# A change to a kernel

A Trainium2 kernel in Tile for eight cores. Each change is traced through the code before it is run; then its result is given, and at the end why.

## The inputs

From the reference program:

~~~python
kernel_name = 'mk_sandwich_d1_jaxref_r4_2ba063'
~~~

The reference program's inputs, by name, type and shape, before any split over the cores:

~~~text
L0_attn_x: bfloat16 [16, 512, 256]
L0_attn_wq: bfloat16 [256, 256]
L0_attn_w_down: bfloat16 [256, 128]
L0_attn_wk_up: bfloat16 [128, 256]
L0_attn_wv_up: bfloat16 [128, 256]
L0_attn_wo: bfloat16 [256, 256]
L0_ffn_w1_w: bfloat16 [1024, 256]
L0_ffn_w1_s: bfloat16 [1024]
L0_ffn_w2_w: bfloat16 [1024, 256]
L0_ffn_w2_s: bfloat16 [1024]
L0_ffn_h1_w: bfloat16 [1024, 1024]
L0_ffn_h1_s: bfloat16 [1024]
L0_ffn_h2_w: bfloat16 [1024, 1024]
L0_ffn_h2_s: bfloat16 [1024]
L0_ffn_w3_w: bfloat16 [256, 1024]
L0_ffn_w3_s: bfloat16 [256]
~~~

## The kernel

This version passes the check below.

~~~python
import numpy as np
import ml_dtypes
from concourse import mybir
import concourse.bass as bass
from concourse.masks import make_identity
AF = mybir.ActivationFunctionType
ALU = mybir.AluOpType
BF = mybir.dt.bfloat16
F32 = mybir.dt.float32
EPS = 1e-5
SYNC = mybir.DependencyInfo(mybir.DependencyClass.Sync, mybir.DependencyReason.DATA)
NOSYNC = mybir.DependencyInfo(mybir.DependencyClass.NoSync, mybir.DependencyReason.DATA)
def input_shard_spec():
    return {"L0_attn_x": (("core_a", "core_b", "hbm"), None, None)}
def rope_tables():
    inv = 1.0 / 10000.0 ** (np.arange(0, 16, 2, dtype=np.float32) / 16)
    ang = np.outer(np.arange(512, dtype=np.float32), inv)
    f = np.arange(128)
    cos = np.cos(ang)[:, (f % 16) // 2].T
    sin = np.sin(ang)[:, (f % 16) // 2].T * np.where(f % 2 == 0, -1.0, 1.0)[:, None]
    return np.stack([cos, sin], axis=1).astype(np.float32).astype(ml_dtypes.bfloat16)
def kernel(tc, ins, outs):
    nc = tc.nc
    out = outs[0]
    from contextlib import ExitStack
    with ExitStack() as st:
        cst = st.enter_context(tc.tile_pool(name="cst", bufs=1))
        wk = st.enter_context(tc.tile_pool(name="wk", bufs=2))
        psS = st.enter_context(tc.tile_pool(name="psS", bufs=1, space=bass.MemoryType.PSUM))
        psO = st.enter_context(tc.tile_pool(name="psO", bufs=1, space=bass.MemoryType.PSUM))
        psM = st.enter_context(tc.tile_pool(name="psM", bufs=3, space=bass.MemoryType.PSUM))
        def mm(name="mm"):
            return psM.tile([128, 512], F32, name=name, tag="mm")
        ident = cst.tile([128, 128], BF, name="ident")
        make_identity(nc, ident[:])
        mhalf = cst.tile([128, 4], F32, name="mhalf")
        nc.vector.memset(mhalf[:], -0.5)
        epst = cst.tile([128, 1], F32, name="epst")
        nc.vector.memset(epst[:], EPS)
        onesp = cst.tile([128, 8, 32], BF, name="onesp")
        nc.vector.memset(onesp[:], 0.0)
        for r in range(8):
            nc.vector.memset(onesp[:, r, r:32:8], 1.0)
        mL = cst.tile([128, 128], BF, name="mL")
        nc.vector.memset(mL[:, 0:64], 0.0)
        nc.vector.memset(mL[:, 64:128], 1.0)
        wz = cst.tile([128, 512], BF, name="wz")
        nc.gpsimd.memset(wz[:], 0.0)
        mR = cst.tile([128, 64], BF, name="mR")
        nc.vector.memset(mR[:], -1e30)
        vp = [cst.tile([128, 4, 16, 32], BF, name=f"vp{b}") for b in range(2)]
        for b in range(2):
            nc.vector.memset(vp[b][:], 0.0)
        nc.scalar.preload_act_table(AF.Sqrt)
        x = [[cst.tile([128, 2, 256], BF, name=f"x{b}{q}") for q in range(2)] for b in range(2)]
        xin = ins["L0_attn_x"]
        for b in range(2):
            for q in range(2):
                nc.sync.dma_start(out=x[b][q][:], in_=xin[b, 256 * q:256 * q + 256, :].rearrange("(t p) f -> p t f", p=128))
        wd = cst.tile([128, 2, 128], BF, name="wd")
        nc.scalar.dma_start(out=wd[:], in_=ins["L0_attn_w_down"][:, :].rearrange("(c p) o -> p c o", p=128))
        wq = cst.tile([128, 2, 256], BF, name="wq")
        nc.scalar.dma_start(out=wq[:], in_=ins["L0_attn_wq"][:, :].rearrange("(c p) o -> p c o", p=128))
        wku = cst.tile([128, 256], BF, name="wku")
        nc.scalar.dma_start(out=wku[:], in_=ins["L0_attn_wk_up"][:, :])
        rt = cst.tile([128, 2, 512], BF, name="rt")
        rtab = nc.inline_tensor(rope_tables(), name="rope_tab")
        nc.scalar.dma_start(out=rt[:], in_=rtab[:, :, :])
        wvu = cst.tile([128, 256], BF, name="wvu")
        nc.sync.dma_start(out=wvu[:], in_=ins["L0_attn_wv_up"][:, :])
        sel = cst.tile([128, 4, 128], BF, name="sel")
        r_, c_ = np.arange(128)[:, None], np.arange(128)[None, :]
        stab = np.stack([(r_ == 32 * (c_ // 32) + 4 * ((c_ // 16) % 2) + blk) for blk in range(4)], axis=1)
        stab = nc.inline_tensor(stab.astype(np.float32).astype(ml_dtypes.bfloat16), name="sel_tab")
        nc.sync.dma_start(out=sel[:], in_=stab[:, :, :])
        par = cst.tile([128, 2], F32, name="par")
        ptab = nc.inline_tensor(
            np.stack([((np.arange(128) // 16) % 2 == e).astype(np.float32) for e in (0, 1)], axis=1), name="par_tab")
        nc.sync.dma_start(out=par[:], in_=ptab[:, :])
        wo = cst.tile([128, 2, 256], BF, name="wo")
        nc.sync.dma_start(out=wo[:], in_=ins["L0_attn_wo"][:, :].rearrange("(c p) o -> p c o", p=128))
        def bcast(name, n):
            t = cst.tile([128, n], BF, name=name + "_b")
            nc.sync.dma_start(out=t[:], in_=ins[name][:].unsqueeze(0).broadcast_to([128, n]))
            return t
        srow = cst.tile([32, 128], BF, name="srow")
        scol = cst.tile([128, 32], F32, name="scol")
        hs1 = cst.tile([128, 8], F32, name="hs1")
        cs12 = cst.tile([128, 8], F32, name="cs12")
        def scales():
            pt = psM.tile([128, 32], BF, name="pt", tag="mm")
            nc.tensor.transpose(pt[:], srow[:], ident[0:32, 0:32])
            nc.vector.tensor_copy(scol[:], pt[:])
            nc.vector.tensor_scalar(hs1[:], scol[:, 0:8], 0.5, None, op0=ALU.mult)
            nc.vector.tensor_tensor(cs12[:], hs1[:], scol[:, 8:16], op=ALU.mult)
        def loadT(name, ci, o):
            t = cst.tile([128, ci, o], BF, name=name + "T")
            nc.sync.dma_start_transpose(t[:], ins[name][:, :])
            return t
        w1r = loadT("L0_ffn_w1_w", 2, 1024)
        w2r = loadT("L0_ffn_w2_w", 2, 1024)
        for i, nm in enumerate(("w1", "w2", "h1", "h2")):
            nc.sync.dma_start(out=srow[8 * i:8 * i + 8, :], in_=ins[f"L0_ffn_{nm}_s"][:].rearrange("(m p) -> m p", p=128))
        h1T = loadT("L0_ffn_h1_w", 8, 1024)
        s3b = bcast("L0_ffn_w3_s", 256)
        h2T = loadT("L0_ffn_h2_w", 8, 1024)
        w3r = loadT("L0_ffn_w3_w", 8, 256)
        h1s, h2s = scol[:, 16:24], scol[:, 24:32]
        w1T, w2T, w3T = w1r, w2r, w3r
        def fold3(c):
            nc.gpsimd.tensor_tensor(w3T[:, c, :], w3r[:, c, :], s3b[:], op=ALU.mult)
        class Op:
            __slots__ = ("eng", "cost", "fn", "deps", "acq", "rel", "prio", "fin", "seq", "at")
        ops = []
        def op(eng, cost, fn, deps=(), acq=(), rel=(), prio=0, at=0):
            o = Op()
            o.eng, o.cost, o.fn, o.deps, o.acq, o.rel, o.prio, o.fin, o.seq, o.at = eng, cost, fn, list(deps), list(acq), list(rel), prio, None, len(ops), at
            ops.append(o)
            return o
        ACT_BIAS = 400
        POOLS = {"f1": 1, "mm": 3, "S": 1, "po": 1, "P": 3}
        class Clock:
            TICK, BASE = 3413.3, 8500
            def __init__(self):
                self.count, self.streak = {}, {}
            def rate(self, k):
                if k not in self.streak:
                    self.streak[k] = self.streak.get(k - 1, 0) + 1 if self.count.get(k - 1, 0) >= 3060 else 0
                return {0: 0.8333, 1: 0.4167}.get(self.streak[k], 0.5128)
            def run(self, t, ns, commit):
                cols = ns / 0.5137
                a = t + self.BASE
                counts = {}
                while cols > 0:
                    k = int(a // self.TICK)
                    for z in range(max(self.streak, default=k - 1) + 1, k):
                        self.rate(z)
                    r = self.rate(k)
                    room = (k + 1) * self.TICK - a
                    n = min(cols, room / r)
                    if commit:
                        self.count[k] = self.count.get(k, 0) + n
                    cols -= n
                    a += n * r + 1e-3
                return a - self.BASE
        def schedule():
            clock = Clock()
            free = {"PE": 0, "ACT": 0, "DVE": 0, "POOL": 0}
            relt = {p: [] for p in POOLS}
            held = {}
            pending = list(ops)
            done = set()
            while pending:
                cands = {}
                for o in pending:
                    if any(d.fin is None for d in o.deps):
                        continue
                    best = None
                    for e, c in (o.eng if isinstance(o.eng, tuple) else ((o.eng, o.cost),)):
                        t = max(free[e], o.at)
                        for d in o.deps:
                            t = max(t, d.fin + (60 if d.eng == e else 170))
                        z = t + c + (ACT_BIAS if e == "ACT" else 0)
                        if best is None or z < best[0]:
                            best = (z, t, e, c)
                    _, t, eng, cost = best
                    ok = True
                    need = {}
                    for p in o.acq:
                        k = len(relt[p]) + need.get(p, 0)
                        need[p] = need.get(p, 0) + 1
                        if k >= POOLS[p]:
                            r = relt[p][k - POOLS[p]] if k - POOLS[p] < len(relt[p]) else None
                            if r is None:
                                ok = False
                                break
                            t = max(t, r + 170)
                    if ok:
                        cands.setdefault(eng, []).append((t, o, eng, cost))
                assert cands, [(o.eng, o.seq) for o in pending][:5]
                best = None
                for e, l in cands.items():
                    t0 = min(c[0] for c in l)
                    pick = min(((c[1].prio, c[1].seq) + c for c in l if c[0] <= t0 + 80), key=lambda z: z[:3])
                    if best is None or pick[2] < best[0]:
                        best = pick[2:]
                t, o, eng, cost = best
                multi = isinstance(o.eng, tuple)
                o.eng = eng
                o.fin = clock.run(t, cost, True) if eng == "PE" else t + cost
                free[o.eng] = o.fin
                held[o] = []
                for p in o.acq:
                    held[o].append((p, len(relt[p])))
                    relt[p].append(None)
                for r in o.rel:
                    for p, k in held[r]:
                        relt[p][k] = o.fin
                pending.remove(o)
                o.fn(eng) if multi else o.fn()
        def copy_on(e, dst, src):
            nc.scalar.copy(dst, src) if e == "ACT" else nc.vector.tensor_copy(dst, src)
        def cop(act, dve, fn, deps=(), acq=(), rel=(), prio=0):
            return op((("ACT", act), ("DVE", dve)), 0, fn, deps, acq, rel, prio)
        W512 = 263
        def stats_ops(key, srcs, deps, prio, psum=False, pre=None):
            n = len(srcs)
            d = {}
            def f():
                if pre:
                    pre()
                stt = wk.tile([128, n, 6], F32, name="stt", tag=f"stt{n}", bufs=4)
                d["mv"] = wk.tile([128, n, 2], F32, name="mv", tag=f"mv{n}", bufs=4)
                d["rs"] = wk.tile([128, n], F32, name="rs", tag=f"rs{n}", bufs=4)
                for i, s_ in enumerate(srcs):
                    nc.vector.bn_stats(stt[:, i, :], s_())
                for i in range(n):
                    nc.vector.bn_aggr(d["mv"][:, i, :], stt[:, i, :])
                nc.vector.tensor_scalar(d["rs"][:], d["mv"][:, :, 1], EPS, None, op0=ALU.add)
            def g():
                nc.gpsimd.tensor_tensor(d["rs"][:], d["rs"][:], mhalf[:, 0:n], op=ALU.pow)
            o1 = op("DVE", 470 * n + 130, f, deps, prio=prio)
            o2 = op("POOL", 700, g, [o1], prio=prio)
            return d, o2
        def apply_ln(d, i, dst, src):
            nc.vector.tensor_scalar(dst, src, d["mv"][:, i, 0:1], d["rs"][:, i:i + 1], op0=ALU.subtract, op1=ALU.mult)
        wqs = cst.tile([128, 2, 256], BF, name="wqs")
        wkus = cst.tile([128, 256], BF, name="wkus")
        def swapped():
            v = lambda t, i: t.rearrange("p (n two) -> p n two", two=2)[:, :, i]
            for i in range(2):
                for c in range(2):
                    nc.gpsimd.tensor_copy(v(wqs[:, c, :], i), v(wq[:, c, :], 1 - i))
                nc.gpsimd.tensor_copy(v(wkus[:], i), v(wku[:], 1 - i))
        SUBS = [(0, 0), (1, 0), (0, 1), (1, 1)]
        xnT = {s_: cst.tile([128, 2, 256], BF, name=f"xnT{s_[0]}{s_[1]}") for s_ in SUBS}
        qT = {s_: cst.tile([128, 2, 256], BF, name=f"qT{s_[0]}{s_[1]}") for s_ in SUBS}
        kT = {s_: cst.tile([128, 2, 2, 256], BF, name=f"kT{s_[0]}{s_[1]}") for s_ in SUBS}
        latT = {s_: cst.tile([128, 256], BF, name=f"latT{s_[0]}{s_[1]}") for s_ in SUBS}
        x2 = cst.tile([128, 8, 256], F32, name="x2")
        shift = cst.tile([128, 8], F32, name="shift")
        x2T = {s_: cst.tile([128, 2, 256], BF, name=f"x2T{s_[0]}{s_[1]}") for s_ in SUBS}
        def proj(s_, prio, first=False, hold=()):
            b, q = s_
            xs = x[b][q]
            xn = []
            at = {(0, 0): 2700, (1, 0): 3500, (0, 1): 4000, (1, 1): 4500}[s_]
            if first:
                d = {}
                def st():
                    stt = wk.tile([128, 2, 6], F32, name="stt", tag="stt2", bufs=4)
                    d["mv"] = wk.tile([128, 2, 2], F32, name="mv", tag="mv2", bufs=4)
                    d["rs"] = wk.tile([128, 2], F32, name="rs", tag="rs2", bufs=4)
                    for t in range(2):
                        nc.vector.bn_stats(stt[:, t, :], xs[:, t, :])
                    for t in range(2):
                        nc.vector.bn_aggr(d["mv"][:, t, :], stt[:, t, :])
                def sq():
                    nc.scalar.activation(d["rs"][:], d["mv"][:, :, 1], AF.Sqrt, bias=epst[:])
                    nc.scalar.preload_act_table(AF.Exp)
                a0 = op("DVE", 850, st, prio=prio, at=at)
                a1 = op("ACT", 200, sq, [a0], prio=prio)
                pre = lambda: nc.vector.reciprocal(d["rs"][:], d["rs"][:])
            else:
                d, a1 = stats_ops(None, [lambda t=t: xs[:, t, :] for t in range(2)], [op("POOL", 0, lambda: None, hold, prio=prio, at=at)], prio)
                pre = lambda: None
            def ap(eng, t):
                if t == 0:
                    pre()
                xt = wk.tile([128, 256], BF, name="xn", bufs=8)
                (nc.vector if eng == "DVE" else nc.gpsimd).tensor_scalar(xt[:], xs[:, t, :], d["mv"][:, t, 0:1], d["rs"][:, t:t + 1], op0=ALU.subtract, op1=ALU.mult)
                xn.append(xt)
            alt = (("DVE", 330),) if first else (("DVE", 270), ("POOL", 1220))
            a2 = op(alt, 0, lambda eng: ap(eng, 0), [a1], prio=prio)
            a2 = op(alt, 0, lambda eng: ap(eng, 1), [a2], prio=prio)
            T = {}
            def tr():
                T["pt"] = psM.tile([128, 2, 256], BF, name="pt", tag="mm")
                for t in range(2):
                    for c in range(2):
                        nc.tensor.transpose(T["pt"][:, c, 128 * t:128 * t + 128], xn[t][:, 128 * c:128 * c + 128], ident[:])
            a3 = op("PE", 280, tr, [a2], acq=["mm"], prio=prio)
            a4 = cop(480, 340, lambda e: copy_on(e, xnT[s_][:], T["pt"][:]), [a3], rel=[a3], prio=prio)
            xT = xnT[s_]
            def lat():
                T["lat"] = mm()
                for c in range(2):
                    nc.tensor.matmul(T["lat"][:, 0:256], lhsT=wd[:, c, :], rhs=xT[:, c, :], start=(c == 0), stop=(c == 1))
            a5 = op("PE", 270, lat, [a4], acq=["mm"], prio=prio)
            a6 = cop(290, 340, lambda e: copy_on(e, latT[s_][:], T["lat"][:, 0:256]), [a5], rel=[a5], prio=prio)
            def qk(dst_name, Ws, rhs):
                T[dst_name] = []
                for W in Ws:
                    ps = mm()
                    T[dst_name].append(ps)
                    n = len(rhs())
                    for g in range(2):
                        for c, r_ in enumerate(rhs()):
                            lw = W[:, c, 128 * g:128 * g + 128] if n == 2 else W[:, 128 * g:128 * g + 128]
                            nc.tensor.matmul(ps[:, 256 * g:256 * g + 256], lhsT=lw, rhs=r_, start=(c == 0), stop=(c == n - 1))
            def rope_ops(name, dst, g0, n, deps, rel):
                tok = slice(256 * q, 256 * q + 256)
                cosb, sinb = [rt[:, i, tok].unsqueeze(1).broadcast_to([128, n, 256]) for i in range(2)]
                v = lambda t: t[:].rearrange("p (a b) -> p a b", a=2)[:, g0:g0 + n]
                R = {}
                def r1():
                    R["a"] = wk.tile([128, 2, 256], BF, name="ra", bufs=3)
                    nc.vector.tensor_tensor(R["a"][:, 0:n], v(T[name][0]), cosb, op=ALU.mult)
                def r2():
                    R["s"] = wk.tile([128, 2, 256], BF, name="sh", bufs=3)
                    nc.vector.tensor_tensor(R["s"][:, 0:n], v(T[name][1]), sinb, op=ALU.mult)
                def r3(eng):
                    (nc.vector if eng == "DVE" else nc.gpsimd).tensor_tensor(dst()[:, g0:g0 + n], R["a"][:, 0:n], R["s"][:, 0:n], op=ALU.add)
                o1 = op("DVE", 310 * n, r1, deps, prio=prio)
                o2 = op("DVE", 310 * n, r2, deps + [o1], rel=rel, prio=prio)
                return op((("DVE", 340 if n == 2 else 210),) + (() if first else (("POOL", 1110),)), 0, r3, [o2], prio=prio)
            def kr():
                if "kr" not in T:
                    T["kr"] = wk.tile([128, 2, 256], BF, name="kr")
                return T["kr"]
            def km(eng, e, g0, n):
                (nc.vector if eng == "DVE" else nc.gpsimd).tensor_scalar(kT[s_][:, e, g0:g0 + n, :], T["kr"][:, g0:g0 + n], par[:, e:e + 1], None, op0=ALU.mult)
            q1 = op("PE", 1060, lambda: qk("q", (wq, wqs), lambda: [xT[:, c, :] for c in range(2)]), [a4], acq=["mm", "mm"], prio=prio)
            kacq = ["mm"] if first else ["mm", "mm"]
            if first:
                def kk(i):
                    ps = psO.tile([128, 512], F32, name="po") if i else mm()
                    T.setdefault("k", []).append(ps)
                    for g in range(2):
                        nc.tensor.matmul(ps[:, 256 * g:256 * g + 256], lhsT=(wku, wkus)[i][:, 128 * g:128 * g + 128], rhs=latT[s_][:], start=True, stop=True)
                k0 = op("PE", 500, lambda: kk(0), [a6], acq=["mm"], prio=prio)
                k1 = op("PE", 500, lambda: kk(1), [k0], acq=["po"], prio=prio)
                rq0 = rope_ops("q", lambda: qT[s_], 0, 1, [q1], [])
                rk0 = rope_ops("k", kr, 0, 1, [k1], [])
                m0 = [op("DVE", 160, lambda e=e: km("DVE", e, 0, 1), [rk0], prio=prio) for e in range(2)]
                rq1 = rope_ops("q", lambda: qT[s_], 1, 1, [q1, m0[1]], [q1])
                rk1 = rope_ops("k", kr, 1, 1, [k1, m0[1]], [k0, k1])
                m1 = [op("DVE", 160, lambda e=e: km("DVE", e, 1, 1), [rk1], prio=prio) for e in range(2)]
                qd, kd = [rq0, rq1], [m0, m1]
            else:
                k1 = op("PE", 540, lambda: qk("k", (wku, wkus), lambda: [latT[s_][:]]), [a6], acq=["mm", "mm"], prio=prio)
                k2 = rope_ops("k", kr, 0, 2, [k1], [k1])
                k3 = [op((("DVE", 270), ("POOL", 1540)), 0, lambda eng, e=e: km(eng, e, 0, 2), [k2], prio=prio) for e in range(2)]
                q2 = rope_ops("q", lambda: qT[s_], 0, 2, [q1], [q1])
                qd, kd = [q2, q2], [k3, k3]
            def v():
                T["v"] = mm()
                for t2 in range(2):
                    nc.tensor.matmul(T["v"][:, 256 * t2:256 * t2 + 256], lhsT=latT[s_][:, 128 * t2:128 * t2 + 128], rhs=wvu[:], start=True, stop=True)
            def ve(eng):
                src = T["v"][:].rearrange("p (n e d) -> p n e d", e=2, d=16)
                for e in range(2):
                    dst = vp[b][:, 2 * q:2 * q + 2, :, 16 * e:16 * e + 16].rearrange("p t (n e) d -> p (t n) e d", e=2)[:, :, e, :]
                    copy_on(eng, dst, src[:, :, e, :])
            v1 = op("PE", 270, v, [a6], acq=["mm"], prio=prio)
            v2 = cop(720, 670, ve, [v1], rel=[v1], prio=prio + 0.1)
            return {"q": qd, "k": kd, "v": v2}
        last_exp = [None]
        def attn(s_, pr, prio):
            b, qb = s_
            T = {}
            outs_ = []
            for g in range(2):
                first_av, prev = None, None
                for e in range(2):
                    for kp in range(qb + 1):
                        diag = kp == qb
                        w = 384 if diag else 512
                        key = (g, e, kp)
                        def S(g=g, e=e, kp=kp, diag=diag, key=key):
                            Sp = psS.tile([128, 4, 512], F32, name="S")
                            T["S", key] = Sp
                            for i in range(2):
                                c0 = 128 if (diag and i == 1) else 0
                                for j in range(4):
                                    r = slice(32 * j, 32 * j + 32)
                                    nc.tensor.matmul(Sp[:, j, 256 * i:256 * i + 256 - c0],
                                                     lhsT=kT[b, kp][r, e, g, 128 * i:128 * i + 128],
                                                     rhs=qT[b, qb][r, g, c0:256], start=(i == 0 or not diag), stop=not diag, skip_group_check=True)
                                if diag:
                                    for j in range(4):
                                        r = slice(32 * j, 32 * j + 32)
                                        nc.tensor.matmul(Sp[:, j, 256 * i:256 * i + 64], lhsT=mL[r, :], rhs=mR[r, :], start=False, stop=(i == 1), skip_group_check=True)
                        def E(key=key, w=w):
                            P = wk.tile([128, 4, 512], BF, name="P", bufs=3)
                            T["P", key] = P
                            nc.scalar.activation(P[:, :, 0:w], T["S", key][:, :, 0:w], AF.Exp, scale=0.25)
                        def A(g=g, e=e, kp=kp, diag=diag, key=key):
                            P = T["P", key]
                            if e == 0 and kp == 0:
                                T["po", g] = psO.tile([128, 512], F32, name="po")
                            po = T["po", g]
                            for i in range(2):
                                kt = 2 * kp + i
                                c0 = 128 if (diag and i == 1) else 0
                                for j in range(4):
                                    nc.tensor.matmul(po[32 * j:32 * j + 32, c0:256], lhsT=vp[b][:, kt, 8 * g + 2 * j + e, :], rhs=P[:, j, 256 * i:256 * i + 256 - c0],
                                                     start=(e == 0 and kp == 0 and i == 0), stop=(e == 1 and diag and i == 1), skip_group_check=True)
                                for blk in range(c0 // 64, 4):
                                    o0 = 256 * i + 64 * blk - c0
                                    for j in range(4):
                                        nc.tensor.matmul(po[32 * j:32 * j + 32, 256:320], lhsT=onesp[:, 4 * e + blk, :], rhs=P[:, j, o0:o0 + 64],
                                                         start=False, stop=(e == 1 and diag and i == 1 and blk == 3), skip_group_check=True)
                        deps = [pr[b, kp]["k"][g][e], pr[s_]["q"][g]] + ([last_exp[0]] if last_exp[0] else [])
                        s1 = op("PE", 260 if diag else 300, S, [d for d in deps], acq=["S"], prio=prio)
                        e1 = op("ACT", 1340 if diag else 1770, E, [s1], acq=["P"], rel=[s1], prio=prio)
                        a1 = op("PE", 420 if diag else 600, A, [e1, pr[b, kp]["v"]] + ([prev] if prev else []), acq=(["po"] if first_av is None else []), rel=[e1], prio=prio + 0.05)
                        if first_av is None:
                            first_av = a1
                        prev = a1
                        outs_.append(e1)
                def rec(g=g):
                    T["rec", g] = wk.tile([128, 64], BF, name="rec")
                    with nc.allow_low_precision("softmax denominators"):
                        nc.vector.reciprocal(T["rec", g][:], T["po", g][:, 256:320])
                def sl(g=g):
                    T["bc", g] = mm("bc")
                    for blk in range(4):
                        nc.tensor.matmul(T["bc", g][:, 64 * blk:64 * blk + 64], lhsT=sel[:, blk, :], rhs=T["rec", g][:], start=True, stop=True)
                def cp(eng, g=g):
                    T["bcs", g] = wk.tile([128, 256], BF, name="bcs")
                    copy_on(eng, T["bcs", g][:], T["bc", g][:, 0:256])
                def nm(g=g):
                    if "oT" not in T:
                        T["oT"] = wk.tile([128, 2, 256], BF, name="oT")
                    nc.vector.tensor_tensor(T["oT"][:, g, :], T["po", g][:, 0:256], T["bcs", g][:], op=ALU.mult)
                r1 = op("DVE", 470, rec, [prev], prio=prio)
                r2 = op("PE", 170, sl, [r1], acq=["mm"], prio=prio)
                r3 = cop(290, 340, cp, [r2], rel=[r2], prio=prio)
                T["n", g] = op("DVE", 350, nm, [r3], rel=[first_av], prio=prio)
            T0 = 4 * b + 2 * qb
            o_prio = prio + 0.02
            def wo_():
                T["y"] = mm()
                for t in range(2):
                    for g in range(2):
                        nc.tensor.matmul(T["y"][:, 256 * t:256 * t + 256], lhsT=T["oT"][:, g, 128 * t:128 * t + 128], rhs=wo[:, g, :], start=(g == 0), stop=(g == 1))
            w1 = op("PE", 540, wo_, [T["n", 0], T["n", 1]], acq=["mm"], prio=o_prio)
            d1, p1 = stats_ops(None, [lambda t=t: T["y"][:, 256 * t:256 * t + 256] for t in range(2)], [w1], o_prio)
            def res(t):
                nc.vector.scalar_tensor_tensor(x2[:, T0 + t, :], T["y"][:, 256 * t:256 * t + 256], d1["rs"][:, t:t + 1], x[b][qb][:, t, :], op0=ALU.mult, op1=ALU.add)
                if t == 1:
                    nc.vector.tensor_tensor(shift[:, T0:T0 + 2], d1["mv"][:, :, 0], d1["rs"][:], op=ALU.mult)
            r3 = op("DVE", 360, lambda: res(0), [p1], prio=o_prio)
            r3 = [op("DVE", 430, lambda: res(1), [r3], rel=[w1], prio=o_prio)]
            d2, p2 = stats_ops(None, [lambda t=t: x2[:, T0 + t, :] for t in range(2)], r3, o_prio)
            def ap2():
                T["xn2"] = []
                for t in range(2):
                    xn = wk.tile([128, 256], BF, name="xn2", bufs=4)
                    apply_ln(d2, t, xn[:], x2[:, T0 + t, :])
                    T["xn2"].append(xn)
            r4 = op("DVE", 680, ap2, [p2], prio=o_prio)
            def tr():
                T["pt"] = psM.tile([128, 2, 256], BF, name="pt", tag="mm")
                for t in range(2):
                    for c in range(2):
                        nc.tensor.transpose(T["pt"][:, c, 128 * t:128 * t + 128], T["xn2"][t][:, 128 * c:128 * c + 128], ident[:])
            r5 = op("PE", 280, tr, [r4], acq=["mm"], prio=o_prio)
            r6 = cop(480, 340, lambda e: copy_on(e, x2T[s_][:], T["pt"][:]), [r5], rel=[r5], prio=o_prio)
            return {"exp": outs_, "x2T": r6}
        H = {}
        def htile(s_, nm):
            if (s_, nm) not in H:
                i = SUBS.index(s_)
                tag = {"h0": f"ha{i % 3}", "h1": f"hb{i % 2}", "h2": f"ha{i % 3}", "pre": f"hp{i % 2}"}[nm]
                H[s_, nm] = wk.tile([128, 8, 256], BF, name=f"{nm}_{i}", tag=tag, bufs=1)
            return H[s_, nm]
        def f1(s_, dep, prio):
            res = []
            for m in range(8):
                T = {}
                def p(k, m=m, T=T):
                    if k == 0:
                        T["A"] = mm("A")
                    for c in range(2):
                        nc.tensor.matmul(T["A"][:, 256 * k:256 * k + 256], lhsT=(w1T, w2T)[k][:, c, 128 * m:128 * m + 128], rhs=x2T[s_][:, c, :], start=(c == 0), stop=(c == 1))
                def th(m=m, T=T):
                    T["t"] = wk.tile([128, 256], BF, name="tanh", bufs=3)
                    nc.scalar.activation(T["t"][:], T["A"][:, 0:256], AF.Tanh, scale=hs1[:, m:m + 1])
                def v(m=m, T=T):
                    u = wk.tile([128, 256], BF, name="u")
                    nc.vector.scalar_tensor_tensor(u[:], T["t"][:], 1.0, T["A"][:, 0:256], op0=ALU.add, op1=ALU.mult)
                    nc.vector.scalar_tensor_tensor(htile(s_, "h0")[:, m, :], u[:], cs12[:, m:m + 1], T["A"][:, 256:512], op0=ALU.mult, op1=ALU.mult)
                a = op("PE", 265, lambda p=p: p(0), [dep], acq=["mm", "f1"], prio=prio)
                a2 = op("PE", 265, lambda p=p: p(1), [a], prio=prio)
                t = op("ACT", 360, th, [a], prio=prio)
                res.append(op("DVE", 800, v, [t, a2], rel=[a], prio=prio))
            return res
        def hu(s_, li, deps, prio, gdep=(), evac=0):
            res = []
            W, s = ((h1T, h1s), (h2T, h2s))[li]
            for u in range(4):
                T = {}
                def p(k, u=u, T=T):
                    if k == 0:
                        T["A"] = mm("A")
                    h = htile(s_, f"h{li}")
                    for z in range(4 * k, 4 * k + 4):
                        i, c = z // 8, z % 8
                        m = 2 * u + i
                        nc.tensor.matmul(T["A"][:, 256 * i:256 * i + 256], lhsT=W[:, c, 128 * m:128 * m + 128], rhs=h[:, c, :], start=(c == 0), stop=(c == 7))
                def ev(eng, u=u, T=T):
                    copy_on(eng, htile(s_, "pre")[:, 2 * u:2 * u + 2, :], T["A"][:].rearrange("p (a b) -> p a b", a=2))
                def f(u=u, T=T, pre=False):
                    for i in range(2):
                        m = 2 * u + i
                        src = htile(s_, "pre")[:, m, :] if pre else T["A"][:, 256 * i:256 * i + 256]
                        nc.scalar.activation(htile(s_, f"h{li + 1}")[:, m, :], src, AF.Gelu, scale=s[:, m:m + 1])
                a = z = op("PE", 525, lambda p=p: p(0), deps, acq=["mm"], prio=prio, at=30000)
                for k in range(1, 4):
                    z = op("PE", 525, lambda p=p, k=k: p(k), [z], prio=prio)
                if u < evac:
                    e = cop(480, 600, ev, [z], rel=[a], prio=prio)
                    res.append(op("ACT", 720, lambda f=f: f(pre=True), [e] + list(gdep), prio=prio))
                else:
                    res.append(op("ACT", 720, f, [z] + list(gdep), rel=[a], prio=prio))
            return res
        fin_prev = [None]
        def fin(s_, deps, prio, tiles=(0, 1)):
            b, qb = s_
            T0 = 4 * b + 2 * qb
            T = {}
            n = len(tiles)
            a, st_ = None, []
            first = None
            for k, t in enumerate(tiles):
                def p(k=k, t=t):
                    if k == 0:
                        T["ps"] = mm()
                    h = htile(s_, "h2")
                    for c in range(8):
                        nc.tensor.matmul(T["ps"][:, 256 * k:256 * k + 256], lhsT=h[:, c, 128 * t:128 * t + 128], rhs=w3T[:, c, :], start=(c == 0), stop=(c == 7))
                a = op("PE", 1060, p, deps + ([fin_prev[0]] if fin_prev[0] else []), acq=(["mm"] if k == 0 else []), prio=prio)
                first = first or a
                st_.append(stats_ops(None, [lambda k=k: T["ps"][:, 256 * k:256 * k + 256]], [a], prio))
            def send():
                ov = out[:, :, :].rearrange("(r b) (q t p) f -> b q t p r f", b=2, q=2, t=2)
                every = wk.tile([128, 8, 512], BF, name="every", bufs=2)
                ev = every[:, :, 0:256 * n]
                with tc.collective(replica_groups=[list(range(8))], shared_outs=[ev], sems=1) as cc:
                    (recv,) = cc.sems
                    o = wk.tile([128, 2, 256], BF, name="o")
                    for k, t in enumerate(tiles):
                        y = wk.tile([128, 256], F32, name="y")
                        d = st_[k][0]
                        nb = wk.tile([128, 1], F32, name="nb")
                        nc.vector.scalar_tensor_tensor(nb[:], d["mv"][:, 0, 0:1], d["rs"][:, 0:1], shift[:, T0 + t:T0 + t + 1], op0=ALU.mult, op1=ALU.add)
                        nc.vector.tensor_scalar(y[:], T["ps"][:, 256 * k:256 * k + 256], d["rs"][:, 0:1], nb[:], op0=ALU.mult, op1=ALU.subtract)
                        nc.vector.tensor_tensor(o[:, k, :], y[:], x2[:, T0 + t, :], op=ALU.add)
                    cc.remote_dma_broadcast_einops(ev, o[:, 0:n, :].rearrange("p t f -> p (t f)"), remote_sem=recv, repeat="R p f -> S p R f")
                    cc.wait_inc(recv, 16, acquire=[ev])
                for k, t in enumerate(tiles):
                    nc.sync.dma_start(out=ov[b, qb, t], in_=ev.rearrange("p r (t f) -> p t r f", t=n)[:, k])
            return op("DVE", 800 * n, send, [z[1] for z in st_], rel=[first], prio=prio)
        sw = op("POOL", 1, swapped, prio=-1)
        def warm():
            wps = mm("warm")
            for _ in range(9):
                nc.tensor.matmul(wps[:], lhsT=mL[:], rhs=wz[:], start=True, stop=True)
        wm = op("PE", 2400, warm, acq=["mm"], prio=-1, at=1000)
        op("POOL", 0, lambda: None, [wm], rel=[wm], prio=-1)
        pr = {}
        pr[0, 0] = proj((0, 0), 0, first=True)
        pr[1, 0] = proj((1, 0), 2)
        pr[0, 1] = proj((0, 1), 4, hold=pr[0, 0]["q"])
        pr[1, 1] = proj((1, 1), 6, hold=pr[0, 0]["q"])
        sc = op("PE", 100, scales, [pr[0, 0]["v"]], acq=["mm"], prio=9)
        sc2 = op("DVE", 300, lambda: None, [sc], rel=[sc], prio=9)
        for c in range(8):
            op("POOL", 625, lambda c=c: fold3(c), prio=50, at=30000)
        at_ = {}
        at_[0, 0] = attn((0, 0), pr, 1)
        at_[1, 0] = attn((1, 0), pr, 3)
        at_[0, 1] = attn((0, 1), pr, 5)
        at_[1, 1] = attn((1, 1), pr, 7)
        GT = op("ACT", 1283, lambda: nc.scalar.preload_act_table(AF.Gelu), [at_[1, 1]["exp"][-1]], prio=8)
        F1P, H0P, H1P, FP = (20, 21, 22, 23), (30, 31, 33, 35), (32, 34, 36, 38), (32.5, 34.5, 36.5, 38.5)
        EV = (4, 2, 0, 0)
        L = {}
        for i, s_ in enumerate(SUBS):
            L[s_, "f1"] = f1(s_, at_[s_]["x2T"], F1P[i])
        for i, s_ in enumerate(SUBS):
            after = L[SUBS[i - 2], "hu1"] if i >= 2 else []
            L[s_, "hu0"] = hu(s_, 0, L[s_, "f1"], H0P[i], gdep=[GT] + after, evac=EV[i])
            L[s_, "hu1"] = hu(s_, 1, L[s_, "hu0"], H1P[i])
            if i < 3:
                fin_prev[0] = fin(s_, L[s_, "hu1"], FP[i])
            else:
                fin(s_, L[s_, "hu1"], FP[i], (0,))
                fin(s_, L[s_, "hu1"], FP[i] + 0.1, (1,))
        ET = mybir.EngineType
        with tc.manual_schedule(engines={ET.PE, ET.Activation, ET.DVE, ET.Pool}):
            schedule()
~~~

## The check

Each version is built for the chip and then run in the instruction-level simulator with its race detector on. The run must end, and the outputs must be finite and agree with the reference within bounds. A version can fail by a data race, a semaphore race, a deadlock, NaN or inf, wrong values, a read of memory that it has not written, or a refusal by the build. The simulator fills memory that was never written with NaN and refuses most reads of bytes that still belong to an earlier tile. Tile gives a tile its slot at its first write; tiles of one tag take their slots in the order in which the code first writes them, while other ready work may be reordered; a deadlock over slots is found when the kernel is built.

## Change 1, to the kernel above

~~~diff
--- before.py
+++ after.py
@@ -117,8 +117,11 @@
             o.eng, o.cost, o.fn, o.deps, o.acq, o.rel, o.prio, o.fin, o.seq, o.at = eng, cost, fn, list(deps), list(acq), list(rel), prio, None, len(ops), at
             ops.append(o)
             return o
-        ACT_BIAS = 400
-        POOLS = {"f1": 1, "mm": 3, "S": 1, "po": 1, "P": 3}
+        PP, AP, OP = (4.3, 6.3, 4, 4.6), (0, 3, 5, 11.3), (3.32, 3.32, 8.22, 7.02)
+        F1P, H0P, H1P, FP = (20, 25.3, 34.4, 23), (30, 18.6, 33, 35), (21.9, 34.0, 37.1, 38), (32.5, 34.5, 36.5, 38.5)
+        EV = (4, 1, 0, 0)
+        ACT_BIAS = 200
+        POOLS = {"f1": 3, "mm": 3, "S": 1, "po": 1, "P": 3}
         class Clock:
             TICK, BASE = 3413.3, 8500
             def __init__(self):
@@ -356,7 +359,7 @@
             v2 = cop(720, 670, ve, [v1], rel=[v1], prio=prio + 0.1)
             return {"q": qd, "k": kd, "v": v2}
         last_exp = [None]
-        def attn(s_, pr, prio):
+        def attn(s_, pr, prio, o_prio):
             b, qb = s_
             T = {}
             outs_ = []
@@ -429,7 +432,6 @@
                 r3 = cop(290, 340, cp, [r2], rel=[r2], prio=prio)
                 T["n", g] = op("DVE", 350, nm, [r3], rel=[first_av], prio=prio)
             T0 = 4 * b + 2 * qb
-            o_prio = prio + 0.02
             def wo_():
                 T["y"] = mm()
                 for t in range(2):
@@ -463,7 +465,7 @@
         def htile(s_, nm):
             if (s_, nm) not in H:
                 i = SUBS.index(s_)
-                tag = {"h0": f"ha{i % 3}", "h1": f"hb{i % 2}", "h2": f"ha{i % 3}", "pre": f"hp{i % 2}"}[nm]
+                tag = {"h0": f"ha{i}", "h1": f"hb{i % 2}", "h2": f"ha{i}", "pre": f"hp{i % 2}"}[nm]
                 H[s_, nm] = wk.tile([128, 8, 256], BF, name=f"{nm}_{i}", tag=tag, bufs=1)
             return H[s_, nm]
         def f1(s_, dep, prio):
@@ -531,7 +533,7 @@
                     h = htile(s_, "h2")
                     for c in range(8):
                         nc.tensor.matmul(T["ps"][:, 256 * k:256 * k + 256], lhsT=h[:, c, 128 * t:128 * t + 128], rhs=w3T[:, c, :], start=(c == 0), stop=(c == 7))
-                a = op("PE", 1060, p, deps + ([fin_prev[0]] if fin_prev[0] else []), acq=(["mm"] if k == 0 else []), prio=prio)
+                a = op("PE", 1060, p, deps + ([fin_prev[0]] if fin_prev[0] else []) + ([a] if a else []), acq=(["mm"] if k == 0 else []), prio=prio)
                 first = first or a
                 st_.append(stats_ops(None, [lambda k=k: T["ps"][:, 256 * k:256 * k + 256]], [a], prio))
             def send():
@@ -561,22 +563,20 @@
         wm = op("PE", 2400, warm, acq=["mm"], prio=-1, at=1000)
         op("POOL", 0, lambda: None, [wm], rel=[wm], prio=-1)
         pr = {}
-        pr[0, 0] = proj((0, 0), 0, first=True)
-        pr[1, 0] = proj((1, 0), 2)
-        pr[0, 1] = proj((0, 1), 4, hold=pr[0, 0]["q"])
-        pr[1, 1] = proj((1, 1), 6, hold=pr[0, 0]["q"])
+        pr[0, 0] = proj((0, 0), PP[0], first=True)
+        pr[1, 0] = proj((1, 0), PP[1])
+        pr[0, 1] = proj((0, 1), PP[2], hold=pr[0, 0]["q"])
+        pr[1, 1] = proj((1, 1), PP[3], hold=pr[0, 0]["q"])
         sc = op("PE", 100, scales, [pr[0, 0]["v"]], acq=["mm"], prio=9)
         sc2 = op("DVE", 300, lambda: None, [sc], rel=[sc], prio=9)
         for c in range(8):
             op("POOL", 625, lambda c=c: fold3(c), prio=50, at=30000)
         at_ = {}
-        at_[0, 0] = attn((0, 0), pr, 1)
-        at_[1, 0] = attn((1, 0), pr, 3)
-        at_[0, 1] = attn((0, 1), pr, 5)
-        at_[1, 1] = attn((1, 1), pr, 7)
+        at_[0, 0] = attn((0, 0), pr, AP[0], OP[0])
+        at_[1, 0] = attn((1, 0), pr, AP[1], OP[1])
+        at_[0, 1] = attn((0, 1), pr, AP[2], OP[2])
+        at_[1, 1] = attn((1, 1), pr, AP[3], OP[3])
         GT = op("ACT", 1283, lambda: nc.scalar.preload_act_table(AF.Gelu), [at_[1, 1]["exp"][-1]], prio=8)
-        F1P, H0P, H1P, FP = (20, 21, 22, 23), (30, 31, 33, 35), (32, 34, 36, 38), (32.5, 34.5, 36.5, 38.5)
-        EV = (4, 2, 0, 0)
         L = {}
         for i, s_ in enumerate(SUBS):
             L[s_, "f1"] = f1(s_, at_[s_]["x2T"], F1P[i])
~~~

### Trace

**Step 1. Hunks in order.**
- Constants: PP, AP, OP, F1P, H0P, H1P, FP and EV become tables defined early. `ACT_BIAS` goes from 400 to 200, and the planner's `f1` count from 1 to 3. `EV` goes from (4,2,0,0) to (4,1,0,0). These reorder the instructions and the use of tag `mm` (3 PSUM banks).
- `attn` takes `o_prio` as an argument, and the line computing it is removed.
- `htile`: h0 and h2 use `ha{i}`, so four tags instead of three, each [128,8,256] bf16 = 4096 B per partition.
- `fin`: the second `p` also depends on the first.
- The `proj` and `attn` calls take their priorities from the tables. The later F1P/EV definitions are removed.

**Step 2. Names.** PP, AP, OP, F1P, H0P, H1P, FP and EV are assigned before `schedule`, in the same function, and each has four entries. The four `attn` calls pass four arguments. The body still uses `o_prio` in `w1`, `stats_ops`, `r3` and later ops, now as a parameter. In `fin`, `a` starts as `None`, so `([a] if a else [])` is empty for k=0 and holds the first op for k=1. No name is left unbound.

**Step 3. Space.** Growth is one 4096 B tag. Is there room? The `cst` pool is roughly 97 KiB: h1T and h2T 16384 each; vp, kT and x2 8192 each; w1r, w2r, w3r, x, xnT, qT and x2T 4096 each; the rest small. `wk` is about 84 KiB: P 12288, ha 16384, hb 8192, hp 8192, every 16384, ra/sh/kr 8192, xn 4096, others small. That gives about 181 KiB, well below the roughly 208 KiB usable that the Trainium skill's SBUF page gives. PSUM is unchanged: S 4 banks, po 1, mm 3, which is 8.

**Step 4. h tiles.** h0 and h2 of one `i` share `ha{i}` with one slot. h2 is first written in `hu(s_, 1, ...)`. Its matmuls depend on all of `L[s_, "hu0"]`, and those Gelus follow every matmul that reads h0. So h0's readers are emitted before h2's first write. Formerly i=3 reused i=0's tag, which needed fin(0) first; that coupling is gone. h1 uses `hb{i % 2}`: for i=2 the Gelu of hu0 carries `after = L[SUBS[0], "hu1"]`, so every reader of h1_0 is already emitted. `pre` exists only for i=0 (hp0) and i=1 (hp1, one unit), so nothing collides.

**Step 5. f1 count 3.** Can three open f1 tiles exhaust `mm` and block themselves? The tile is taken by `a`. Then `a2`, `t` and `v` need no planner slot, and `rel=[a]` on `v` frees it, so each open tile drains. Tanh tiles: `bufs=3` and at most three open f1 units give at most three live. `u` is written and consumed inside one `v`.
Does the second half spoil the first? `p(0)` completes columns 0:256, then `p(1)` with start clears the bank's bits. By the skill's PSUM page the clear touches bits, not data, and group 0 is already closed. The Tanh read shares the bank with `p(1)`'s write, but Tile orders same-bank pairs of two engines. This closes.

**Step 6. Readers without a planner edge.** f1 reads `hs1` and `cs12`, yet its ops do not depend on `sc`. Could new priorities emit a Tanh first? `sc` depends on `pr[0,0]["v"]` and has prio 9. f1(0,0) needs x2T(0,0), which follows A, which needs that same v, and then a long chain. Both need `mm`. Once both are candidates, `sc` starts no later, and prio 9 beats 20 in the 80 ns window. So `sc` is emitted first.
`fold3` likewise has no edge to `fin`. Its eight POOL ops start at 30000 and cost 5000 in all, with POOL nearly idle by then, and fin follows GT and two layers. The new priorities do not bring fin forward past that.
`swapped` has prio -1 at time 0, before any q matmul.

**Step 7. Slot deadlock through GT.** A hu0 unit with `u >= evac` frees its `mm` only in a Gelu that needs GT, and GT needs the last exp of (1,1). For i=1, units 1, 2 and 3 are now such units: three, equal to `"mm": 3`. If all three were taken while attention (1,1) still needed `mm` for `sl` of g=0, po would stay held, P would fill, and `assert cands` would fire.
Rough times: 24 exps cost 35600 of ACT in total, and (0,1) and (1,1) account for 24880. With a single S slot, each exp is followed by a gap of about 600 (170+260+170), which admits one Tanh of 360. f1(0) and f1(1) need 16 Tanhs, and f1(1) has prio 25.3 behind 20. So f1(1) finishes well into the last two attentions. Each hu0 unit needs 2100 of PE, against spare PE of about 900 per exp period, and u0 evacuates first. Attention's own `sl` has prio 11.3 against 18.6. Taking all three slots before g=0 of (1,1) is normalised looks late, though this is an estimate and the full list schedule cannot be run by hand.

**Step 8. The same question for hu0(2).** Its Gelus wait on hu1(0), which needs `mm`. H1P[0]=21.9 is below H0P[2]=33, and f1(2) at 34.4 must finish before hu0(2) exists. hu0(0) evacuates all four units, so hu1(0) follows GT closely. The margin is wider than before.

**Step 9. Pools the planner does not count.** `kr` has two slots, and proj order is now by 4.3, 6.3, 4, 4.6. Could (1,1) want a slot while (1,0)'s `km` is still unplaced on DVE? `km` may also go to POOL, and a slot freed by (0,1) serves if any free slot is taken. `ra` and `sh` have three slots. `r2` and `r3` of a chain become ready 60 after the previous op, inside the 80 window, so a chain normally finishes before an equal or worse priority starts. `xn` has 8 slots for 8 tiles. `oT`: the third tile needs wo of (0,0) at 3.32, emitted long before. A small risk remains.

**Step 10. fin and the collective.** The added edge stops k=1 from running before `T["ps"]` exists. The order of sends is still chained by `fin_prev`, and both single-tile fins of (1,1) follow fin(0,1). All cores build the same order. `every` and its wait are untouched.

**Step 11. Weighing.** No printed line changes a value, shape or operand. What changes is order, and Tile derives the waits from it. The riskiest new access is the use of `mm` by hu0(1) with three unevacuated units. It is held off by f1(1)'s late completion and by the planner taking a slot only once its release is placed. If it failed, it would be a build-time slot cycle. The forecast is a pass.

Verdict before the run: it passes the check (chance of passing: 72 in 100).

### Result

The version passed the check.

## Why change 1 passed

A near version deadlocked:

~~~text
concourse.bass_interp.DeadlockException: Deadlock detected!
Tile A_2380 (needed by I-2381, InstMatmult from kernel.py::479) is waiting for a slot of tag 'mm' of pool 'psM' (bufs=3); all of that tag's slots are held by A_2350, A_2357, A_2364.
Tile h0_3_2371 (needed by I-2372, InstTensorScalarPtr from kernel.py::486) is waiting for a slot of tag 'ha0' of pool 'wk' (bufs=1); all of that tag's slots are held by h2_0_2297.
If the tiles on a line above must be live at the same time, raise bufs= for their tag or give some of them another tag.
[cut]
~~~

From that version to this one:

~~~diff
--- before.py
+++ after.py
@@ -466,5 +466,5 @@
             if (s_, nm) not in H:
                 i = SUBS.index(s_)
-                tag = {"h0": f"ha{i % 3}", "h1": f"hb{i % 2}", "h2": f"ha{i % 3}", "pre": f"hp{i % 2}"}[nm]
+                tag = {"h0": f"ha{i}", "h1": f"hb{i % 2}", "h2": f"ha{i}", "pre": f"hp{i % 2}"}[nm]
                 H[s_, nm] = wk.tile([128, 8, 256], BF, name=f"{nm}_{i}", tag=tag, bufs=1)
             return H[s_, nm]
~~~

The riskiest place is a slot cycle that the planner cannot foresee. `POOLS` counts `f1`, `mm`, `S`, `po` and `P`, but not the `ha` tags, while `"f1": 3` lets f1 units hold all three `mm` slots.

In the near version `ha{i % 3}` puts i=0 and i=3 on `ha0` with `bufs=1`. The message shows `h0_3_2371` waiting for `ha0`, held by `h2_0_2297`, and `A_2380` waiting for `mm`, held by `A_2350`, `A_2357` and `A_2364`. These are likely f1 tiles of (1,1). Their `v` ops must write `h0_3` before the `mm` tiles become free. `h2_0` becomes free only after the fin matmuls of (0,0), which write a `T["ps"]` tile, also of tag `mm`. Tiles of one tag are first written in code order, so that tile likely stands behind `A_2380`, closing the cycle.

With `ha{i}`, `h0_3` takes `ha3`, which no earlier sub-block holds; h2 of (1,1) follows h0's readers through `L[s_, "hu0"]`. The rule is the check's slot rule plus the message.

The blamed tag line also stands in the kernel before change 1, which passed. Its `"f1": 1` and different priorities likely protected it; its exact order is not shown here.

On a chip. No chip run of this version is shown, and a pass in the simulator leaves that open.

The trace in hindsight. The forecast was right. Step 4 decided it: "Formerly i=3 reused i=0's tag, which needed fin(0) first; that coupling is gone" is the dependency in the message, though the trace did not join it to the three `mm` slots that step 5 opened to f1. One sentence is false: step 11 says that no printed line changes a value, shape or operand, but `EV[1]` going from 2 to 1 makes unit 1 of `hu0` for (1,0) feed its Gelus from the fp32 PSUM tile instead of the bf16 `pre` copy, so that operand and its rounding change; the outputs still agreed within bounds. Steps 6, 7 and 9 rested on estimates of the list schedule: the `mm` cycle through `GT`, `sc` before the first Tanh, and the `kr`, `ra` and `sh` slots. The passing build settles that none of these deadlocks in this order, and the check that no wrong value follows; it does not confirm the estimated times.

To carry over. When a change reorders a hand-planned schedule or lets more units stay open, list the tags the planner does not count, and check whether a single-slot tile's last reader needs a slot held by ops waiting to write that tag.
